# A change to a kernel

A Trainium2 kernel in raw Bass. Each change is traced through the code before it is run; then its result is given, and at the end why.

## The kernel

This version passes the check below. Parts that the changes do not touch are left out, as marked.

~~~python
from contextlib import ExitStack
import numpy as np
import concourse.bass as bass
from concourse import mybir
F32 = mybir.dt.float32
BF16 = mybir.dt.bfloat16
F32R = mybir.dt.float32r
I32 = mybir.dt.int32
ALU = mybir.AluOpType
ACT = mybir.ActivationFunctionType
AX_X = mybir.AxisListType.X
P = 128
S = 2048
E = 128
NT = S // P
NB = S // 512
# ... lines 17 to 28 left out
NE = 8
# ... lines 30 to 32 left out
HD = DI // MH
CONV = 4
INTER = 344
RE = 16
# ... lines 37 to 72 left out
class Core:
    def __init__(self, nc):
        self.nc, self.sems = nc, []
    def sem(self, name):
        self.sems.append(self.nc.alloc_semaphore(name=name))
        return self.sems[-1]
# ... lines 79 to 82 left out
    def sb(self, ctx, name, shape, dt=F32, side=None):
        return ctx.enter_context(self.nc.sbuf_tensor(name, shape, dt, side=side))
    def w(self, name, rows=P):
        a, b = W_COLS[name]
        if a >= W_LATER:
            return self.W2[0:rows, a - W_LATER:b - W_LATER]
        return self.W[0:rows, a:b]
# ... lines 90 to 95 left out
    def k(self, name):
        a, b = K_COLS[name]
        return self.K[:, a:b]
# ... lines 99 to 106 left out
    zeroed = g.sem("cleared")
# ... lines 108 to 133 left out
def front_stage(g, pre, wq, wk, bq, bk, first, rope, tail=None, eps=1e-5):
    nc = g.nc
    with ExitStack() as ctx:
        cut = g.sb(ctx, pre + "cut", [P, 2, 512], I32)
        if tail:
            wo, bo = tail
            Y = g.sb(ctx, pre + "Y0", [P, NT, E])
            A = g.sb(ctx, pre + "A0", [P, 2, 4, E])
            AT = g.sb(ctx, pre + "AT0", [P, 2, 512])
            inv = g.sb(ctx, pre + "inv0", [P, NB, 4 * H])
            st = g.sb(ctx, pre + "stats0", [P, NB, 4, 6])
            mv = g.sb(ctx, pre + "mean_var0", [P, NB, 4, 2])
            var = g.sb(ctx, pre + "var0", [P, NB, 4])
            rstd = g.sb(ctx, pre + "rstd0", [P, NB, 4])
            nb = g.sb(ctx, pre + "minus_mean0", [P, NB, 4])
# ... lines 149 to 152 left out
        ps = ctx.enter_context(nc.psum_tensor(pre + "front_ps", [P, 8, 512], F32))
        S_ = lambda name: g.sem(pre + name)
        sel_clear, sel_in, v_ones = S_("k_spread_clear"), S_("k_spread_in"), S_("v_ones")
        xt_ps, xt_sb, xrt_ps, xrt_sb = S_("xt_ps"), S_("xt_sb"), S_("xrt_ps"), S_("xrt_sb")
# ... lines 157 to 163 left out
        blk = lambda t, b: t[:, 4 * b:4 * b + 4, :]
        four = lambda v: v.rearrange("p (q e) -> p q e", e=E)
        cols = lambda b: slice(512 * b, 512 * b + 512)
        turned, source = (g.OT[:, 0, :], g.XQ) if rope else (g.XQ, g.XQ)
# ... lines 168 to 184 left out
        with nc.Block() as block:
# ... lines 186 to 213 left out
            def _(pe):
                def open_slot(one):
                    k = items.index(one)
                    if k >= len(banks):
                        kind, b = items[k - len(banks)]
# ... lines 219 to 238 left out
                def project(one):
                    bank = open_slot(one)
                    kind, b = one
# ... lines 242 to 294 left out
            def _(act):
# ... lines 296 to 303 left out
                def high(one):
                    kind, b = one
# ... lines 306 to 340 left out
            def _(dve):
                def split(one):
                    kind, b = one
# ... lines 344 to 356 left out
                stats = Count(stepped)
# ... lines 358 to 412 left out
        self.before = stream[:cuts[0]]
# ... lines 414 to 424 left out
        for st in range(len(self.steps)):
# ... lines 426 to 437 left out
        elif one[0] in ("query", "turn", "exp", "spread", "value", "late"):
# ... lines 439 to 479 left out
def attention_stage(g, pre, causal, wq, wv, bq, bv):
# ... lines 481 to 484 left out
    with ExitStack() as ctx:
# ... lines 486 to 499 left out
        cleared = g.sem(pre + "shift_cleared")
        max_ps, max_read = g.sem(pre + "max_scores"), g.sem(pre + "max_scores_read")
        folded, split = g.sem(pre + "maxima_folded"), g.sem(pre + "maxima_split")
        ring_ps, ring_read = g.sem(pre + "ring_filled"), g.sem(pre + "ring_read")
        q_shifted = g.sem(pre + "queries_shifted")
        pv_done, ot_done = g.sem(pre + "pv_done"), g.sem(pre + "ot_done")
        late_full, late_cut, late_low = g.sem(pre + "late_full"), g.sem(pre + "late_cut"), g.sem(pre + "late_low")
        tokens = g.OT[:, 0, :] if causal else g.XQ
# ... lines 508 to 522 left out
        with nc.Block() as block:
            @block.gpsimd
            def _(pool):
                pool.memset(shift[:].bitcast(F32), 0.0).then_inc(cleared, 1)
                for u in range(len(units)):
# ... lines 528 to 530 left out
                    for jp in range(2):
                        pool.tensor_tensor(q_shift[:, u % 2, jp, :], q_open[:, u % 2, jp, :].bitcast(F32),
                                           shift_row[:, u % 2, :], ALU.add).then_inc(q_shifted, 1)
            @block.tensor
            def _(pe):
# ... lines 536 to 572 left out
                def turn(one):
# ... lines 574 to 577 left out
                    if u == 0:
                        pe.wait_ge(cleared, 1)
# ... lines 580 to 638 left out
                def sums(st):
# ... lines 640 to 644 left out
                    pe.wait_ge(ring_read, plan.exp_at[("exp", st, HG - 1)] + 1)
# ... lines 646 to 670 left out
            def _(act):
                def copy_out(u):
                    i, n = units[u]
                    act.wait_ge(pv_done, plan.first[u] + plan.key_tiles(u))
                    nc.scalar.copy(g.OT[:, n, 512 * i:512 * i + 512], psO[:]).then_inc(ot_done, 1)
                for r, one in enumerate(plan.act_work):
# ... lines 677 to 696 left out
                    if one[0] == "query":
# ... lines 698 to 700 left out
                        nc.scalar.copy(q_open[:, u % 2, jp, :], ps2[:, r % RING, :]).then_inc(ring_read, 1)
                        continue
                    if one[0] == "turn":
# ... lines 704 to 706 left out
                        nc.scalar.copy(shift_row[:, u % 2, :], ps2[:, r % RING, :]).then_inc(ring_read, 1)
                        continue
                    _, st, j = one
                    u, s = steps[st]
                    lo = low(u, s)
                    if st >= 2 and j == 0:
                        act.wait_ge(pv_done, st - 1)
                    nc.scalar.activation(probs[:, st % 2, j, lo:512], bank(r)[:, lo:512],
                                         ACT.Exp, scale=SCALE).then_inc(ring_read, 1)
# ... lines 716 to 719 left out
            def _(dve):
                dve.wait_ge(cleared, 1)
# ... lines 722 to 756 left out
class Count:
    def __init__(self, sem):
        self.sem, self.n = sem, 0
    def up(self, ins):
        ins.then_inc(self.sem, 1)
        self.n += 1
        return self.n
def token_stats(dve, src, st, mv, var, eps, stepped, var_done):
    for i in range(4):
        at = stepped.up(dve.bn_stats(st[:, i, :], src[:, i, :]))
    dve.wait_ge(stepped.sem, at)
    for i in range(4):
        at = stepped.up(dve.bn_aggr(mv[:, i, :], st[:, i, :]))
    dve.wait_ge(stepped.sem, at)
    dve.tensor_scalar(var, mv[:, :, 1], eps, None, ALU.add).then_inc(var_done, 1)
def minus_mean(dve, mv, rstd, nb, ready):
    dve.scalar_tensor_tensor(out=nb, in0=mv[:, :, 0], scalar=-1.0, in1=rstd, op0=ALU.mult,
                             op1=ALU.mult).then_inc(ready, 1)
def apply_norm(nc, dst, src, rstd, nb, done):
# ... lines 776 to 784 stand in the diff
        inv = g.sb(ctx, pre + "inv", [P, NB, 4 * H])
        st = g.sb(ctx, pre + "stats", [P, 3, NB, 4, 6])
        mv = g.sb(ctx, pre + "mean_var", [P, 3, NB, 4, 2])
        var = g.sb(ctx, pre + "var", [P, 3, NB, 4])
        rstd = g.sb(ctx, pre + "rstd", [P, 3, NB, 4])
        nb = g.sb(ctx, pre + "minus_mean", [P, 3, NB, 4])
        ps = ctx.enter_context(nc.psum_tensor(pre + "tail_ps", [P, 8, 512], F32))
        bias_in, rstd1, affine = g.sem(pre + "bias_in"), g.sem(pre + "rstd1"), g.sem(pre + "ln1_affine")
        o_ps, inv_done, a_done = g.sem(pre + "o_ps"), g.sem(pre + "inv_done"), g.sem(pre + "a_done")
        at_ps, at_sb, wo_ps = g.sem(pre + "at_ps"), g.sem(pre + "at_sb"), g.sem(pre + "wo_ps")
        y_done, stepped = g.sem(pre + "y_done"), g.sem(pre + "stats_step")
        var1, nb1, applied1 = g.sem(pre + "var1"), g.sem(pre + "minus_mean1"), g.sem(pre + "applied1")
        X1T = g.sb(ctx, "e2_X1T", [P, NB, 512])
        gates = g.sb(ctx, "e2_gates", [P, NT, NE])
        left = g.sb(ctx, "e2_left", [P, 8, NE])
        mark = g.sb(ctx, "e2_mark", [P, 8, NE])
        pick = g.sb(ctx, "e2_pick", [P, 2, 8, NE])
        best = g.sb(ctx, "e2_best", [P, 8])
        first = g.sb(ctx, "e2_first", [P, 8])
# ... lines 804 to 825 stand in the diff
        row4 = lambda name: over_tiles(g.r(name), 4)
        with nc.Block() as block:
            @block.sync
# ... lines 829 to 834 stand in the diff
                    if b:
                        pe.wait_ge(a_done, b)
                    for i in range(4):
                        t = 4 * b + i
                        for n in range(NG):
                            mm = pe.transpose(ps[:, i, P * n:P * n + P], g.OT[:, n, P * t:P * t + P], g.k("ident"))
                    mm.then_inc(o_ps, 1)
                def turn(b):
# ... lines 843 to 845 left out
                    for i in range(4):
                        mm = pe.transpose(ps[:, 4, P * i:P * i + P], A[:, b % 2, i, :], g.k("ident"))
                    mm.then_inc(at_ps, 1)
                def project(b):
# ... lines 850 to 852 left out
                    for i in range(4):
                        mm = pe.matmul(ps[:, 5, P * i:P * i + P], AT[:, b % 2, P * i:P * i + P], g.w(wo),
# ... lines 855 to 862 left out
                def turn_x1(b):
                    pe.wait_ge(affine, 2 * b + 2)
                    if b:
                        pe.wait_ge(xt_sb, b)
                    for i in range(4):
                        mm = pe.transpose(ps[:, 6, P * i:P * i + P], g.X1[:, 4 * b + i, :], g.k("ident"))
                    mm.then_inc(xt_ps, 1)
                def gate(b):
                    pe.wait_ge(xt_sb, b + 1)
                    if b == 0:
                        pe.wait_ge(y_done, NB)
                        pe.wait_ge(w2_in, 16)
                    for i in range(4):
                        mm = pe.matmul(ps[:, 5 - b // 2, NE * (4 * (b % 2) + i):NE * (4 * (b % 2) + i) + NE], X1T[:, b, P * i:P * i + P],
                                       g.w("fg"), start=True, stop=True)
                    mm.then_inc(logits, 1)
                def turn_comb(b):
                    pe.wait_ge(comb_done, b // 2 + 1)
                    if b:
                        pe.wait_ge(ct_sb, b)
                    else:
                        pe.wait_ge(xt_sb, NB)
                    for i in range(4):
                        mm = pe.transpose(ps[0:NE, 6, P * i:P * i + P], comb[:, 4 * b + i, :], g.k("ident"))
                    mm.then_inc(ct_ps, 1)
                def biases(b):
# ... lines 889 to 929 stand in the diff
                        pe.wait_ge(ut_sb, b)
                    else:
                        pe.wait_ge(ct_sb, NB)
# ... lines 933 to 949 stand in the diff
            def _(pool):
                half4 = g.half[:, 0:4]
                def power(x, b, var_done, done):
                    pool.wait_ge(var_done, b + 1)
                    pool.tensor_tensor(rstd[:, x, b, :], var[:, x, b, :], half4, ALU.pow).then_inc(done, 1)
                for b in range(NB):
                    pool.tensor_tensor(blk(g.Y, b), blk(g.X, b), row4(bo), ALU.add).then_inc(bias_in, 1)
                for k in range(NB + 1):
                    if k < NB:
                        power(0, k, var1, rstd1)
                    if k:
                        b = k - 1
                        pool.wait_ge(applied1, 4 * b + 4)
                        pool.tensor_tensor(blk(g.X1, b), blk(g.X1, b), row4("ln1w"), ALU.mult).then_inc(affine, 1)
                        pool.wait_ge(affine, 2 * b + 1)
                        pool.tensor_tensor(blk(g.X1, b), blk(g.X1, b), row4("ln1b"), ALU.add).then_inc(affine, 1)
                pool.memset(g.UT[:, 0:CONV - 1], 0.0).then_inc(ut_clear, 1)
                for b in range(NB):
                    pool.wait_ge(bias_in, NB)
                    pool.tensor_tensor(blk(g.X, b), blk(g.X, b), row4("ln2b"), ALU.add).then_inc(resid, 1)
                for b in range(NB):
                    power(1, b, var2, rstd2)
                    pool.wait_ge(applied2, 4 * b + 4)
                    pool.tensor_tensor(blk(g.Y, b), blk(g.Y, b), row4("ln2w"), ALU.mult).then_inc(affine2, 1)
# ... lines 974 to 990 stand in the diff
                    act.wait_ge(at_ps, b + 1)
                    nc.scalar.copy(AT[:, b % 2, :], ps[:, 4, :]).then_inc(at_sb, 1)
                def apply1(b):
                    act.wait_ge(nb1, b + 1)
                    apply_norm(nc, blk(g.X1, b), blk(g.Y, b), rstd[:, 0, b, :], nb[:, 0, b, :], applied1)
                def copy_x1t(b):
                    act.wait_ge(xt_ps, b + 1)
                    nc.scalar.copy(X1T[:, b, :], ps[:, 6, :]).then_inc(xt_sb, 1)
                def exponent(h):
                    act.wait_ge(shifted, h + 1)
                    nc.scalar.activation(gates[:, 8 * h:8 * h + 8], gates[:, 8 * h:8 * h + 8], ACT.Exp).then_inc(exps, 1)
                def copy_ct(b):
# ... lines 1003 to 1028 stand in the diff
                    nc.scalar.activation(g.UT[:, at:at + 512], ps[:, 6, :], ACT.Identity, scale=g.c("mnorm")).then_inc(ut_sb, 1)
                copy_at(0)
                copy_at(1)
                for b in range(NB):
                    apply1(b)
                    if b + 2 < NB:
                        copy_at(b + 2)
                    if b:
# ... lines 1037 to 1060 stand in the diff
            def _(dve):
                stats = Count(stepped)
                def normalized(b):
                    dve.wait_ge(o_ps, b + 1)
                    if b >= 2:
                        dve.wait_ge(at_ps, b - 1)
                    slots = ps[:, 0:4, :].rearrange("p q (h w) -> p (q h) w", w=32)
                    dve.reciprocal(inv[:, b, :], slots[:, :, D]).then_inc(inv_done, 1)
                    dve.wait_ge(inv_done, b + 1)
                    dve.tensor_tensor(A[:, b % 2].rearrange("p q (h d) -> p (q h) d", d=D), slots[:, :, 0:D],
                                      over_cols(inv[:, b, :], D), ALU.mult).then_inc(a_done, 1)
                def residual(b):
                    dve.wait_ge(wo_ps, b + 1)
                    dve.wait_ge(bias_in, b + 1)
                    dve.tensor_tensor(blk(g.Y, b), blk(g.Y, b), four(ps[:, 5, :]), ALU.add).then_inc(y_done, 1)
                    dve.wait_ge(y_done, b + 1)
                    token_stats(dve, blk(g.Y, b), st[:, 0, b], mv[:, 0, b], var[:, 0, b, :], eps, stats, var1)
                def mean1(b):
                    dve.wait_ge(rstd1, b + 1)
                    minus_mean(dve, mv[:, 0, b], rstd[:, 0, b, :], nb[:, 0, b, :], nb1)
# ... lines 1081 to 1091 left out
                def gate_scores(h):
                    gt = gates[:, 8 * h:8 * h + 8]
                    dve.wait_ge(logits, 2 * h + 2)
                    dve.tensor_tensor(gt, ps[:, 5 - h, 0:8 * NE].rearrange("p (t e) -> p t e", e=NE),
                                      over_tiles(g.r("fgb"), 8), ALU.add).then_inc(logits_read, 1)
                    dve.wait_ge(logits_read, h + 1)
                    then(dve.tensor_reduce(best[:], gt, AX_X, ALU.max))
                    dve.tensor_tensor(gt, gt, over_cols(best[:], NE), ALU.subtract).then_inc(shifted, 1)
                def gate_choice(h):
                    gt = gates[:, 8 * h:8 * h + 8]
                    dve.wait_ge(exps, h + 1)
                    then(dve.tensor_reduce(first[:], gt, AX_X, ALU.add))
                    then(dve.reciprocal(best[:], first[:]))
                    then(dve.tensor_tensor(gt, gt, over_cols(best[:], NE), ALU.mult))
                    left_now = gt
                    for i in range(2):
                        then(dve.tensor_reduce(best[:], left_now, AX_X, ALU.max))
                        then(dve.tensor_tensor(mark[:], left_now, over_cols(best[:], NE), ALU.is_equal))
                        then(dve.tensor_tensor(mark[:], mark[:], over_tiles(g.k("rank"), 8), ALU.mult))
                        then(dve.tensor_reduce(first[:], mark[:], AX_X, ALU.max))
                        then(dve.tensor_tensor(pick[:, i], mark[:], over_cols(first[:], NE), ALU.is_equal))
                        if i == 0:
                            then(dve.scalar_tensor_tensor(out=left[:], in0=pick[:, 0], scalar=-2.0, in1=gt,
                                                          op0=ALU.mult, op1=ALU.add))
                            left_now = left[:]
# ... lines 1117 to 1135 stand in the diff
                    dve.wait_ge(rstd2, b + 1)
# ... lines 1137 to 1164 stand in the diff
                stats3(NB - 1)
                mean3(NB - 1)
def state_space_stage(g, m):
    nc = g.nc
    C = NT
    ITEMS, COPY_B, COPY_C, X0, X1, T_X0, Z0, T_X1, Z1, T_B = 9, 0, 1, 2, 3, 4, 5, 6, 7, 8
    with ExitStack() as ctx:
        sb = lambda name, shape: g.sb(ctx, "mx_" + name, shape)
# ... lines 1173 to 1191 left out
        ps = ctx.enter_context(nc.psum_tensor("mx_ps", [P, 8, 512], F32))
        S_ = lambda name: g.sem("mx_" + name)
# ... lines 1194 to 1201 left out
        cleared, carried, state_done = S_("state_cleared"), S_("carried"), S_("state")
        y_ps, y_scaled, y_sum, y_out = S_("y_ps"), S_("y_scaled"), S_("y_sum"), S_("y_out")
# ... lines 1204 to 1210 left out
        with nc.Block() as block:
# ... lines 1212 to 1222 left out
            def _(pe):
# ... lines 1224 to 1240 left out
                def gate(n, half):
                    bank = slot(n, (Z0, Z1)[half])
                    for i in range(2):
                        t = U0 + P * (4 * n + 2 * half + i)
                        mm = pe.matmul(bank[:, DI * i:DI * i + DI], g.UT[:, t:t + P], g.w("mzdt")[:, 0:DI],
                                       start=True, stop=True)
                    mm.then_inc(ring_ps, 1)
# ... lines 1248 to 1278 left out
                def outputs(c):
# ... lines 1280 to 1291 left out
                    else:
                        pe.wait_ge(cleared, 1)
                    pe.matmul(y_bank(c)[:, DI:2 * DI], xbc[:, n % 2, 3, P * i:P * i + P], states[:, c % 4, :],
                              start=True, stop=True).then_inc(y_ps, 1)
# ... lines 1296 to 1341 left out
            def _(act):
                def copy_pad(n, x):
                    act.wait_ge(ring_ps, ITEMS * n + x + 1)
                    nc.scalar.copy(pad[:, x, U0 + 512 * n:U0 + 512 * n + 512], ring(ITEMS * n + x)).then_inc(ring_read, 1)
# ... lines 1346 to 1354 left out
                def skips(n, x):
                    k = ITEMS * n + (T_X0, T_X1)[x]
                    act.wait_ge(xd_done, 2 * n + x + 1)
                    if n >= 2:
                        act.wait_ge(y_ps, 4 * (n - 2) + 4)
                    for h in range(2):
                        src = ring(k).rearrange("p (t c) -> p t c", c=P)[:, :, HD * h:HD * h + HD]
                        at = 2 * x + h
                        ins = nc.scalar.activation(skip[:, n % 2, :, HD * at:HD * at + HD], src, ACT.Copy,
                                                   scale=g.r("dskip")[:, at:at + 1])
# ... lines 1365 to 1372 left out
                def copy_b(n):
# ... lines 1374 to 1377 left out
                    nc.scalar.copy(btok[:, n % 2].rearrange("p t c -> p (t c)"), ring(k)).then_inc(ring_read, 1)
                def spread_a(c):
                    if c >= 4:
                        act.wait_ge(d_ps, c - 3)
                    for h in range(MH):
                        nc.scalar.activation(al[:, c % 4, h, :], g.k("upto"), ACT.Copy,
                                             scale=a[:, c, h:h + 1]).then_inc(al_done, 1)
                def exponent(c):
                    act.wait_ge(d_ps, c + 1)
                    if c >= 8:
                        act.wait_ge(y_ps, c - 7)
                    nc.scalar.activation(seg[:, c % 8].rearrange("p h i -> p (h i)"), d_bank(c), ACT.Exp).then_inc(exp_done, 1)
# ... lines 1390 to 1433 left out
            def _(dve):
# ... lines 1435 to 1437 left out
                def convolve(n, x):
# ... lines 1439 to 1441 left out
                    if n >= 2:
                        dve.wait_ge(sc_ps, 4 * (n - 2) + 4)
                        dve.wait_ge(y_ps, 4 * (n - 2) + 4)
# ... lines 1445 to 1453 left out
                def values(n, x):
                    k = ITEMS * n + (T_X0, T_X1)[x]
                    dve.wait_ge(ring_ps, k + 1)
                    if n >= 2:
                        dve.wait_ge(y_ps, 4 * (n - 2) + 4)
                    scale = dt[:, 4 * n:4 * n + 4, 2 * x:2 * x + 2].unsqueeze(3).to_broadcast([P, 4, 2, HD])
                    dve.tensor_tensor(heads2(xd[:, n % 2], x), ring(k).rearrange("p (t h w) -> p t h w", t=4, h=2), scale,
                                      ALU.mult).then_inc(xd_done, 1)
                def decayed(n):
# ... lines 1463 to 1467 left out
                    scale = decay[:, 1, 4 * n:4 * n + 4, :].rearrange("p t h -> p (t h)")
# ... lines 1469 to 1480 left out
                def carry_on(c):
                    if c == 0:
                        dve.wait_ge(cleared, 1)
# ... lines 1484 to 1489 left out
                    if c >= 3:
                        dve.wait_ge(y_ps, c - 2)
                    dve.tensor_tensor(states[:, (c + 1) % 4, :], carry[:], s_bank(c)[:, P:P + DI], ALU.add)\
                       .then_inc(state_done, 1)
                def finish(c):
                    n, i = c // 4, c % 4
                    dve.wait_ge(y_ps, c + 1)
# ... lines 1497 to 1501 left out
                    dve.tensor_tensor(y, y, y_bank(c)[:, 0:DI], ALU.add).then_inc(y_sum, 1)
# ... lines 1503 to 1507 left out
                dve.memset(states[:, 0, :], 0.0).then_inc(cleared, 1)
# ... lines 1509 to 1551 left out
def mixer_tail_stage(g, m, out, eps=1e-5, eps_rms=1e-6):
# ... lines 1553 to 1557 left out
    with ExitStack() as ctx:
# ... lines 1559 to 1565 left out
        st = g.sb(ctx, "t3_stats", [P, 2, NB, 4, 6])
        mv = g.sb(ctx, "t3_mean_var", [P, 2, NB, 4, 2])
        var = g.sb(ctx, "t3_var", [P, 2, NB, 4])
        rstd = g.sb(ctx, "t3_rstd", [P, 2, NB, 4])
        nb = g.sb(ctx, "t3_minus_mean", [P, 2, NB, 4])
# ... lines 1571 to 1578 left out
        c_all = g.sb(ctx, "t3_c_all", [P, 2, RE, 512])
        hid = g.sb(ctx, "t3_hid", [P, 2, 512])
        prod = g.sb(ctx, "t3_prod", [P, 2, 512])
        ps = ctx.enter_context(nc.psum_tensor("t3_ps", [P, 8, 512], F32))
        A, B = ps[:, 6, :], ps[:, 7, :]
        S_ = lambda x: g.sem("t3_" + x)
        squares, sums_in, rms_done = S_("squares"), S_("mean_squares"), S_("rms")
        turned, xs_sb, o_ps, y_done, xy_done = S_("xs_turned"), S_("xs_copied"), S_("out_ps"), S_("y"), S_("x_plus_y")
        squares2, sums2, rms2 = S_("squares2"), S_("mean_squares2"), S_("rms2")
        scaled, n_ps, n_sb = S_("scaled"), S_("n_turned"), S_("n_copied")
# ... lines 1589 to 1592 left out
        c_out, c_in = S_("c_stored"), [S_("c_spread%d" % n) for n in range(4)]
# ... lines 1594 to 1596 left out
        blk = lambda t, b: t[:, 4 * b:4 * b + 4, :]
        four = lambda v: v.rearrange("p (q e) -> p q e", e=E)
        with nc.Block() as block:
# ... lines 1600 to 1622 left out
            def _(pool):
                half4 = g.half[:, 0:4]
                def power(dst, src, due, b, done):
                    pool.wait_ge(due, b + 1)
                    pool.tensor_tensor(dst, src, half4, ALU.pow).then_inc(done, 1)
# ... lines 1628 to 1645 left out
            def _(pe):
# ... lines 1647 to 1668 left out
                def gate_up(b, n):
# ... lines 1670 to 1676 left out
                    pe.matmul(A[0:r, :], g.w("mg")[:, P * n:P * n + r], NTt[:], start=True, stop=True).then_inc(gate_ps, 1)
# ... lines 1678 to 1714 left out
                def products(b, x):
# ... lines 1716 to 1720 left out
                    pe.matmul(ps[:, k % 2, :], xw("gate", e), XT[:, b % 2, :], start=True, stop=True).then_inc(gu_ps, 1)
# ... lines 1722 to 1769 left out
            def _(act):
# ... lines 1771 to 1776 left out
                def copy_xs(b):
                    for n in range(2):
                        act.wait_ge(turned, 2 * b + n + 1)
                        if b and n == 0:
                            act.wait_ge(o_ps, b)
                        nc.scalar.activation(xsT[:, n, :], (A, B)[n], ACT.Identity, scale=g.c("mssm", n)).then_inc(xs_sb, 1)
# ... lines 1783 to 1791 left out
                def copy_n(b):
                    act.wait_ge(n_ps, b + 1)
                    nc.scalar.activation(NTt[:], B, ACT.Identity, scale=g.c("mpost")).then_inc(n_sb, 1)
                def silu3(b, n):
# ... lines 1796 to 1799 left out
                    nc.scalar.activation(hid3[0:r, n, :], A[0:r, :], ACT.Silu).then_inc(acted3, 1)
# ... lines 1801 to 1803 left out
                def copy_x(b):
# ... lines 1805 to 1807 left out
                    nc.scalar.copy(XT[:, b % 2, :], B).then_inc(x_sb, 1)
                def sigmoid(b):
# ... lines 1810 to 1812 left out
                    nc.scalar.activation(score[:].rearrange("p t e -> p (t e)"), A[:, 0:4 * RE], ACT.Sigmoid).then_inc(sig, 1)
# ... lines 1814 to 1819 left out
                def copy_out(b):
# ... lines 1821 to 1823 left out
                    nc.scalar.copy(outT[:], ps[:, 5, :]).then_inc(out_sb, 1)
# ... lines 1825 to 1865 left out
            def _(dve):
                stats = Count(stepped)
                routing = Count(routed)
                def mean_squares(b):
                    dve.wait_ge(squares, 4 * b + 4)
                    dve.tensor_scalar(ss[:, 0, b, :], ss[:, 0, b, :], 1.0 / DI, eps_rms, ALU.mult, ALU.add).then_inc(sums_in, 1)
                def residual(b):
                    dve.wait_ge(o_ps, b + 1)
                    dve.wait_ge(rms_done, b + 1)
                    for i in range(4):
                        dve.scalar_tensor_tensor(out=g.Y[:, 4 * b + i, :], in0=A[:, P * i:P * i + P],
                                                 scalar=rms[:, 0, b, i:i + 1], in1=g.X[:, 4 * b + i, :],
                                                 op0=ALU.mult, op1=ALU.add).then_inc(y_done, 1)
                def mean_squares2(b):
                    dve.wait_ge(squares2, 4 * b + 4)
                    dve.tensor_scalar(ss[:, 1, b, :], ss[:, 1, b, :], 1.0 / E, eps_rms, ALU.mult, ALU.add).then_inc(sums2, 1)
                def scale(b):
                    dve.wait_ge(rms2, b + 1)
                    dve.wait_ge(y_done, 4 * b + 4)
                    if b:
                        dve.wait_ge(n_ps, b)
                    dve.tensor_tensor(normed[:], blk(g.Y, b), over_cols(rms[:, 1, b, :], E), ALU.mult).then_inc(scaled, 1)
# ... lines 1888 to 1892 left out
                def add_mlp(b):
                    dve.wait_ge(down3, b + 1)
                    dve.wait_ge(xy_done, b + 1)
                    dve.tensor_tensor(blk(g.Y, b), blk(g.Y, b), four(A), ALU.add).then_inc(sum_done, 1)
                    dve.wait_ge(sum_done, b + 1)
                    token_stats(dve, blk(g.Y, b), st[:, 0, b], mv[:, 0, b], var[:, 0, b, :], eps, stats, var1)
                def mean(b):
# ... lines 1900 to 1918 left out
                def copy_c(b):
                    dve.wait_ge(c_turned, b + 1)
                    if b >= 2:
                        dve.wait_ge(c_out, 16 * (b - 1))
                    dve.tensor_copy(cT[:, b % 2, :], B[0:RE, :]).then_inc(c_sb, 1)
                def hidden(b, x):
# ... lines 1925 to 1936 left out
                    if (x - 1) % 4 == 0:
                        dve.wait_ge(c_in[(x - 1) // 4], 16 * b + 16)
                    if k >= 2:
                        dve.wait_ge(down, k - 1)
                    dve.tensor_tensor(h, p, c_all[:, b % 2, order[x], :], ALU.mult).then_inc(h_done, 1)
                def finish(b):
                    dve.wait_ge(back, b + 1)
                    dve.tensor_tensor(blk(g.Y, b), blk(g.X, b), four(A), ALU.add).then_inc(fin, 1)
# ... lines 1945 to 1959 left out
                for b in range(NB):
                    c = b + 1
                    for x in range(NX):
# ... lines 1963 to 1981 left out
                        if x == 10:
                            mean(c)
# ... lines 1984 to 1991 left out
def layers(nc, aps, out):
    with ExitStack() as ctx:
        g = Core(nc)
        g.aps = aps
        g.X = g.sb(ctx, "X", [P, NT, E])
# ... lines 1997 to 2003 left out
        g.half = g.sb(ctx, "minus_half", [P, NT])
# ... lines 2005 to 2007 left out
        def attention(pre, causal, wq, wk, wv, bq, bk, bv, tail=None):
            with ExitStack() as actx:
                g.QP = g.sb(actx, pre + "QP", [P, 2, S], F32R)
                g.VA = g.sb(actx, pre + "VA", [P, NT, V_ROW])
# ... lines 2012 to 2014 left out
                    g.k_spread = g.sb(lctx, pre + "k_spread", [P, 2, NP * P], F32R)
                    front_stage(g, pre, wq, wk, bq, bk, NB - 1 if causal else 0, causal, tail)
                attention_stage(g, pre, causal, wq, wv, bq, bv)
        with ExitStack() as octx:
            g.OT = g.sb(octx, "OT", [P, NG, S], side="right")
            attention("a_", False, "wq", "wk", "wv", "bq", "bk", "bv")
            attention("f_", True, "fq", "fk", "fv", "fbq", "fbk", "fbv", ("wo", "bo"))
            g.W2 = g.sb(ctx, "W2", [P, W_N - W_LATER])
# ... lines 2023 to 2028 stand in the diff
        with ExitStack() as mctx:
            m = Mamba()
            m.xs = g.sb(mctx, "m_xs", [P, NT, DI])
            state_space_stage(g, m)
            with ExitStack() as xctx:
                g.XW = g.sb(xctx, "experts_w", [P, X_N])
                g.c_rows = nc.dram_tensor("c_rows", (NB, RE, 512), F32, kind="Internal").ap()
                g.experts_in = g.sem("experts_in")
                mixer_tail_stage(g, m, out)
def host_layout(inputs):
# ... lines 2039 to 2044 left out
    parts = {
        "wq": f[a + "Wq"], "wk": f[a + "Wk"], "wv": f[a + "Wv"], "wo": f[a + "Wo"],
        "fq": fw[0:E].T, "fk": fw[E:2 * E].T, "fv": fw[2 * E:].T, "fo": f["L0_ffn_out_proj_w"].T,
        "fg": f["L0_ffn_gate_w"].T, "fe": f["L0_ffn_expert_w"].transpose(2, 0, 1).reshape(E, NE * E),
# ... lines 2049 to 2062 left out
    rows = {
        "bv": f[a + "bv"], "bo": f[a + "bo"], "fbv": fb[2 * E:], "fbo": f["L0_ffn_out_proj_b"],
# ... lines 2065 to 2069 left out
    experts = {
        "gate": stack("w_gate", "shared_gate_w", (2, 0, 1)), "up": stack("w_up", "shared_up_w", (2, 0, 1)),
# ... lines 2072 to 2111 left out
~~~

## The check

Each version is built for the chip and then run in the instruction-level simulator with its race detector on. The run must end, and the outputs must be finite and agree with the reference within bounds. A version can fail by a data race, a semaphore race, a deadlock, NaN or inf, wrong values, a read of memory that it has not written, or a refusal by the build. The simulator fills memory that was never written with NaN and refuses most reads of bytes that still belong to an earlier tile.

## Change 1, to the kernel above

~~~diff
--- before.py
+++ after.py
@@ -776,9 +776,8 @@
     for i in range(4):
         nc.scalar.activation(dst[:, i, :], src[:, i, :], ACT.Identity, scale=rstd[:, i:i + 1],
                              bias=nb[:, i:i + 1]).then_inc(done, 1)
-def attention_tail_stage(g, pre, wo, bo, eps=1e-5):
+def attention_tail_stage(g, pre, wo, bo, eps=1e-5, eps_rms=1e-6):
     nc = g.nc
-    DVE_E, ACT_E = 4, NE - 4
     with ExitStack() as ctx:
         A = g.sb(ctx, pre + "A", [P, 2, 4, E])
         AT = g.sb(ctx, pre + "AT", [P, 2, 512])
@@ -804,22 +803,25 @@
         comb = g.sb(ctx, "e2_comb", [P, NT, NE])
         combT = g.sb(ctx, "e2_combT", [NE, 2, 512])
         eb = g.sb(ctx, "e2_eb", [NE, E])
-        scaled = A
+        c_all = g.sb(ctx, "e2_c_all", [P, 2, NE, 512])
+        hid = g.sb(ctx, "e2_hid", [P, 3, 512])
+        yT = g.sb(ctx, "e2_yT", [P, 2, 512])
         eb_in, w2_in = g.sem("e2_bias_in"), g.sem("later_weights_in")
         xt_ps, xt_sb, logits = g.sem("e2_xt_ps"), g.sem("e2_xt_sb"), g.sem("e2_logits")
         gate_step, shifted, exps, comb_done = (g.sem("e2_" + x) for x in ("gate_step", "shifted", "exps", "comb"))
         logits_read = g.sem("e2_logits_read")
         ct_ps, ct_sb, bias_ps = g.sem("e2_ct_ps"), g.sem("e2_ct_sb"), g.sem("e2_bias_ps")
-        e_ps, e_added, e_scaled = g.sem("e2_expert_ps"), g.sem("e2_expert_added"), g.sem("e2_expert_scaled")
-        s_added, moe = g.sem("e2_scaled_added"), g.sem("e2_moe")
+        c_out, c_in = g.sem("e2_comb_stored"), [g.sem("e2_comb_spread%d" % n) for n in range(4)]
+        hid_done, hid_used = g.sem("e2_hid"), g.sem("e2_hid_used")
+        yt_sb, y_ps, moe = g.sem("e2_yT"), g.sem("e2_y_ps"), g.sem("e2_moe")
         var2, nb2, applied2, rstd2 = (g.sem("ln2_" + x) for x in ("var", "minus_mean", "applied", "rstd"))
         affine2, resid = g.sem("ln2_affine"), g.sem("ln2_resid")
-        ms = g.sb(ctx, "u_mean_square", [P, NB, 4])
-        u_scale = g.sb(ctx, "u_scale", [P, NB, 4])
+        v3 = g.sb(ctx, "u_var", [P, NB, 2, 4])
+        r3 = g.sb(ctx, "u_rstd", [P, NB, 2, 4])
         u_nb = g.sb(ctx, "u_minus_mean", [P, NB, 4])
         U = g.sb(ctx, "u_tokens", [P, 2, 4, E])
-        ms_step, u_scaled, u_mean, u_done, ut_ps, ut_sb, ut_clear = (g.sem("u_" + x) for x in (
-            "step", "scale", "mean", "tokens", "turned", "copied", "cleared"))
+        u_var, u_mean, u_done, ut_ps, ut_sb, ut_clear = (g.sem("u_" + x) for x in (
+            "var", "mean", "tokens", "turned", "copied", "cleared"))
         var3, nb3, applied3, rstd3 = (g.sem("l2n_" + x) for x in ("var", "minus_mean", "applied", "rstd"))
         blk = lambda t, b: t[:, 4 * b:4 * b + 4, :]
         four = lambda v: v.rearrange("p (q e) -> p q e", e=E)
@@ -829,6 +831,15 @@
             def _(sp):
                 sp.dma_start(g.W2[:], g.aps["weights"][:, W_LATER:W_N]).then_inc(w2_in, 16)
                 sp.dma_start(eb[:], g.aps["expert_b"]).then_inc(eb_in, 16)
+                for b in range(NB):
+                    sp.wait_ge(ct_sb, b + 1)
+                    sp.dma_start(g.e2_rows[b], combT[:, b % 2, :]).then_inc(c_out, 16)
+                    sp.wait_ge(c_out, 16 * b + 16)
+                    if b >= 2:
+                        sp.wait_ge(hid_done, NE * (b - 1))
+                    for half in range(2):
+                        sp.dma_start(c_all[:, b % 2, 4 * half:4 * half + 4, :],
+                                     g.e2_rows[b, 4 * half:4 * half + 4].partition_broadcast(P)).then_inc(c_in[2 * (b % 2) + half], 16)
             @block.tensor
             def _(pe):
                 def heads(b):
@@ -889,41 +900,22 @@
                     pe.wait_ge(ct_sb, b + 1)
                     if b == 0:
                         pe.wait_ge(eb_in, 16)
-                    else:
-                        pe.wait_ge(moe, b)
-                    for i in range(4):
-                        mm = pe.matmul(ps[:, 7, P * i:P * i + P], combT[:, b % 2, P * i:P * i + P], eb[:],
-                                       start=(i == 0), stop=False)
-                    mm.then_inc(bias_ps, 1)
-                def expert(t):
-                    if t == 0:
                         pe.wait_ge(a_done, NB)
-                    if t == 2:
-                        pe.wait_ge(logits_read, 2)
-                    if t >= 3:
-                        pe.wait_ge(e_added, DVE_E * (t - 2))
-                    for half in range(2):
-                        if t >= 3 and half:
-                            pe.wait_ge(e_scaled, ACT_E * (t - 2))
-                        pe.matmul(ps[:, 2 * (t % 3) + half, :], X1T[:, t // 4, P * (t % 4):P * (t % 4) + P],
-                                  g.w("fe")[:, 512 * half:512 * half + 512],
-                                  start=True, stop=True).then_inc(e_ps, 1)
-                def add_scaled(t):
-                    i = t % 4
-                    pe.wait_ge(e_scaled, ACT_E * (t + 1))
-                    for e in range(ACT_E):
-                        mm = pe.matmul(ps[:, 7, P * i:P * i + P], g.k("ident"), scaled[:, t % 2, e, :],
-                                       start=False, stop=(i == 3 and e == ACT_E - 1))
-                    mm.then_inc(s_added, 1)
-                for b in range(NB):
-                    turn_x1(b)
-                    if b:
-                        gate(b - 1)
-                gate(NB - 1)
-                expert(0)
-                expert(1)
-                turn_comb(0)
-                expert(2)
+                    elif b >= 2:
+                        pe.wait_ge(yt_sb, b - 1)
+                    pe.matmul(ps[:, b % 2, :], eb[:], combT[:, b % 2, :], start=True, stop=False).then_inc(bias_ps, 1)
+                def expert(b, e):
+                    k = NE * b + e
+                    pe.wait_ge(hid_done, k + 1)
+                    pe.matmul(ps[:, b % 2, :], g.w("fe")[:, P * e:P * e + P], hid[:, k % 3, :],
+                              start=False, stop=(e == NE - 1)).then_inc(hid_used, 1)
+                def turn_y(b):
+                    pe.wait_ge(yt_sb, b + 1)
+                    if b >= 2:
+                        pe.wait_ge(moe, b - 1)
+                    for i in range(4):
+                        mm = pe.transpose(ps[:, 2 + b % 2, P * i:P * i + P], yT[:, b % 2, P * i:P * i + P], g.k("ident"))
+                    mm.then_inc(y_ps, 1)
                 def turn_u(b):
                     pe.wait_ge(u_done, 4 * b + 4)
                     if b:
@@ -933,17 +925,25 @@
                     for i in range(4):
                         mm = pe.transpose(ps[:, 6, P * i:P * i + P], U[:, b % 2, i, :], g.k("ident"))
                     mm.then_inc(ut_ps, 1)
-                for t in range(NT):
-                    b, i = t // 4, t % 4
-                    if i == 0:
-                        biases(b)
-                    if i == 2 and b >= 2:
-                        turn_u(b - 2)
-                    if i == 1 and b + 1 < NB:
-                        turn_comb(b + 1)
-                    add_scaled(t)
-                    if t + 3 < NT:
-                        expert(t + 3)
+                for b in range(NB):
+                    turn_x1(b)
+                    if b:
+                        gate(b - 1)
+                gate(NB - 1)
+                turn_comb(0)
+                turn_comb(1)
+                for b in range(NB):
+                    biases(b)
+                    for e in range(NE):
+                        expert(b, e)
+                        if e == 1 and b:
+                            turn_y(b - 1)
+                        if e == 3 and b + 2 < NB:
+                            turn_comb(b + 2)
+                        if e == 5 and b == NB - 1:
+                            turn_u(0)
+                turn_y(NB - 1)
+                turn_u(1)
                 turn_u(NB - 2)
                 turn_u(NB - 1)
             @block.gpsimd
@@ -974,17 +974,9 @@
                     pool.wait_ge(affine2, 2 * b + 1)
                     pool.wait_ge(resid, b + 1)
                     pool.tensor_tensor(blk(g.Y, b), blk(g.Y, b), blk(g.X, b), ALU.add).then_inc(affine2, 1)
-                    power(2, b, var3, rstd3)
-                    pool.wait_ge(rstd3, b + 1)
-                    pool.tensor_tensor(ms[:, b, :], mv[:, 2, b, :, 1], rstd[:, 2, b, :], ALU.mult).then_inc(ms_step, 1)
-                    pool.wait_ge(ms_step, 4 * b + 1)
-                    pool.tensor_tensor(ms[:, b, :], ms[:, b, :], rstd[:, 2, b, :], ALU.mult).then_inc(ms_step, 1)
-                    pool.wait_ge(ms_step, 4 * b + 2)
-                    pool.tensor_scalar(ms[:, b, :], ms[:, b, :], 1e-6, None, ALU.add).then_inc(ms_step, 1)
-                    pool.wait_ge(ms_step, 4 * b + 3)
-                    pool.tensor_tensor(ms[:, b, :], ms[:, b, :], half4, ALU.pow).then_inc(ms_step, 1)
-                    pool.wait_ge(ms_step, 4 * b + 4)
-                    pool.tensor_tensor(u_scale[:, b, :], ms[:, b, :], rstd[:, 2, b, :], ALU.mult).then_inc(u_scaled, 1)
+                    pool.wait_ge(u_var, b + 1)
+                    pool.tensor_tensor(r3[:, b].rearrange("p x t -> p (x t)"), v3[:, b].rearrange("p x t -> p (x t)"),
+                                       g.half[:, 0:8], ALU.pow).then_inc(rstd3, 1)
             @block.scalar
             def _(act):
                 def copy_at(b):
@@ -1003,26 +995,23 @@
                     act.wait_ge(ct_ps, b + 1)
                     if b >= 2:
                         act.wait_ge(bias_ps, b - 1)
+                        act.wait_ge(c_out, 16 * (b - 1))
                     nc.scalar.copy(combT[:, b % 2, :], ps[0:NE, 6, :]).then_inc(ct_sb, 1)
-                def scale(t):
-                    act.wait_ge(e_ps, 2 * t + 2)
-                    if t % 8 == 0:
-                        act.wait_ge(comb_done, t // 8 + 1)
-                    if t >= 2:
-                        act.wait_ge(s_added, t - 1)
-                    for e in range(ACT_E):
-                        nc.scalar.activation(scaled[:, t % 2, e, :], ps[:, 2 * (t % 3) + 1, P * e:P * e + P], ACT.Copy,
-                                             scale=comb[:, t, DVE_E + e:DVE_E + e + 1]).then_inc(e_scaled, 1)
+                def copy_y(b):
+                    act.wait_ge(hid_used, NE * b + NE)
+                    if b >= 2:
+                        act.wait_ge(y_ps, b - 1)
+                    nc.scalar.copy(yT[:, b % 2, :], ps[:, b % 2, :]).then_inc(yt_sb, 1)
                 def apply2(b):
                     act.wait_ge(nb2, b + 1)
                     apply_norm(nc, blk(g.Y, b), blk(g.Y, b), rstd[:, 1, b, :], nb[:, 1, b, :], applied2)
                 def apply3(b):
                     act.wait_ge(nb3, b + 1)
-                    apply_norm(nc, blk(g.X, b), blk(g.Y, b), rstd[:, 2, b, :], nb[:, 2, b, :], applied3)
+                    apply_norm(nc, blk(g.X, b), blk(g.Y, b), r3[:, b, 0, :], nb[:, 2, b, :], applied3)
                     act.wait_ge(u_mean, b + 1)
                     if b >= 2:
                         act.wait_ge(ut_ps, b - 1)
-                    apply_norm(nc, U[:, b % 2], blk(g.Y, b), u_scale[:, b, :], u_nb[:, b, :], u_done)
+                    apply_norm(nc, U[:, b % 2], blk(g.Y, b), r3[:, b, 1, :], u_nb[:, b, :], u_done)
                 def copy_ut(b):
                     act.wait_ge(ut_ps, b + 1)
                     at = CONV - 1 + 512 * b
@@ -1037,24 +1026,23 @@
                         copy_x1t(b - 1)
                 copy_x1t(NB - 1)
                 exponent(0)
+                copy_ct(0)
+                copy_ct(1)
+                exponent(1)
                 for b in range(NB):
-                    for i in range(4):
-                        if b == 0 and i == 0:
-                            copy_ct(0)
-                        scale(4 * b + i)
-                        if b == 0 and i == 0:
-                            exponent(1)
-                        if i == 0 and b >= 2:
-                            apply3(b - 2)
-                        if i == 1 and b:
-                            apply2(b - 1)
-                        if i == 1 and b + 1 < NB:
-                            copy_ct(b + 1)
-                        if i == 3 and b >= 2:
-                            copy_ut(b - 2)
-                apply2(NB - 1)
+                    if b + 2 < NB:
+                        copy_ct(b + 2)
+                    if b:
+                        apply2(b - 1)
+                    if b == NB - 1:
+                        copy_ut(0)
+                    copy_y(b)
+                    if b >= 2:
+                        apply3(b - 2)
+                copy_ut(1)
                 apply3(NB - 2)
                 copy_ut(NB - 2)
+                apply2(NB - 1)
                 apply3(NB - 1)
                 copy_ut(NB - 1)
             @block.vector
@@ -1117,19 +1105,18 @@
                     then(dve.tensor_tensor(pick[:, 0], pick[:, 0], pick[:, 1], ALU.add))
                     dve.tensor_tensor(comb[:, 8 * h:8 * h + 8], pick[:, 0], gt, ALU.mult).then_inc(comb_done, 1)
                     dve.wait_ge(comb_done, h + 1)
-                def experts(t):
-                    dve.wait_ge(e_ps, 2 * t + 1)
-                    for e in range(DVE_E):
-                        if e:
-                            dve.wait_ge(e_added, DVE_E * t + e)
-                        dve.scalar_tensor_tensor(
-                            out=g.Y[:, t, :], in0=ps[:, 2 * (t % 3), P * e:P * e + P],
-                            scalar=comb[:, t, e:e + 1], in1=(g.Y if e else g.X1)[:, t, :],
-                            op0=ALU.mult, op1=ALU.add).then_inc(e_added, 1)
+                def product(b, e):
+                    k = NE * b + e
+                    if e % 4 == 0:
+                        dve.wait_ge(c_in[2 * (b % 2) + e // 4], 16 * (b // 2) + 16)
+                    if k == 0:
+                        dve.wait_ge(xt_sb, NB)
+                    if k >= 3:
+                        dve.wait_ge(hid_used, k - 2)
+                    dve.tensor_tensor(hid[:, k % 3, :], X1T[:, b, :], c_all[:, b % 2, e, :], ALU.mult).then_inc(hid_done, 1)
                 def mixture(b):
-                    dve.wait_ge(s_added, 4 * b + 4)
-                    dve.wait_ge(e_added, DVE_E * (4 * b + 4))
-                    dve.tensor_tensor(blk(g.Y, b), blk(g.Y, b), four(ps[:, 7, :]), ALU.add).then_inc(moe, 1)
+                    dve.wait_ge(y_ps, b + 1)
+                    dve.tensor_tensor(blk(g.Y, b), blk(g.X1, b), four(ps[:, 2 + b % 2, :]), ALU.add).then_inc(moe, 1)
                     dve.wait_ge(moe, b + 1)
                     token_stats(dve, blk(g.Y, b), st[:, 1, b], mv[:, 1, b], var[:, 1, b, :], eps, stats, var2)
                 def mean2(b):
@@ -1137,28 +1124,29 @@
                     minus_mean(dve, mv[:, 1, b], rstd[:, 1, b, :], nb[:, 1, b, :], nb2)
                 def stats3(b):
                     dve.wait_ge(affine2, 2 * b + 2)
-                    token_stats(dve, blk(g.Y, b), st[:, 2, b], mv[:, 2, b], var[:, 2, b, :], eps, stats, var3)
+                    token_stats(dve, blk(g.Y, b), st[:, 2, b], mv[:, 2, b], v3[:, b, 0, :], eps, stats, var3)
+                    dve.tensor_scalar(v3[:, b, 1, :], mv[:, 2, b, :, 1], 1.0 + eps_rms, eps * eps_rms,
+                                      ALU.mult, ALU.add).then_inc(u_var, 1)
                 def mean3(b):
                     dve.wait_ge(rstd3, b + 1)
-                    minus_mean(dve, mv[:, 2, b], rstd[:, 2, b, :], nb[:, 2, b, :], nb3)
-                    dve.wait_ge(u_scaled, b + 1)
-                    minus_mean(dve, mv[:, 2, b], u_scale[:, b, :], u_nb[:, b, :], u_mean)
+                    minus_mean(dve, mv[:, 2, b], r3[:, b, 0, :], nb[:, 2, b, :], nb3)
+                    minus_mean(dve, mv[:, 2, b], r3[:, b, 1, :], u_nb[:, b, :], u_mean)
                 gate_scores(0)
                 gate_choice(0)
+                gate_scores(1)
+                gate_choice(1)
                 for b in range(NB):
-                    for i in range(4):
-                        experts(4 * b + i)
-                        if i == 0 and b:
+                    for e in range(NE):
+                        product(b, e)
+                        if e == 3 and b:
                             mixture(b - 1)
-                        if i == 0 and b >= 2:
+                        if e == 5 and b:
+                            mean2(b - 1)
+                        if e == 1 and b >= 2:
+                            stats3(b - 2)
+                        if e == 4 and b >= 2:
                             mean3(b - 2)
-                        if i == 1 and b:
-                            mean2(b - 1)
-                        if b == 0 and i == 0:
-                            gate_scores(1)
-                            gate_choice(1)
-                        if i == 3 and b:
-                            stats3(b - 1)
+                stats3(NB - 2)
                 mixture(NB - 1)
                 mean3(NB - 2)
                 mean2(NB - 1)
@@ -2023,6 +2011,7 @@
             g.UT = g.sb(ctx, "UT", [P, CONV - 1 + S])
             g.X1 = g.sb(octx, "X1", [P, NT, E])
             g.Y = g.sb(octx, "f_Y", [P, NT, E])
+            g.e2_rows = nc.dram_tensor("e2_rows", (NB, NE, 512), F32, kind="Internal").ap()
             attention_tail_stage(g, "f_", "fo", "fbo")
         g.recycle()
         g.Y = g.sb(ctx, "Y", [P, NT, E])
~~~

### Trace

1. The diff, in order.
- The signature gains `eps_rms`; `DVE_E, ACT_E` go.
- Buffers: `scaled` goes. `c_all` [P,2,8,512], `hid` [P,3,512] and `yT` [P,2,512] arrive. `v3`, `r3` replace `ms`, `u_scale`.
- Semaphores: the `e_*`, `s_added`, `ms_step`, `u_scaled` names go. `c_out`, four `c_in`, `hid_done`, `hid_used`, `yt_sb`, `y_ps`, `u_var` arrive.
- SP: stores `combT` to `e2_rows`, then broadcasts it into `c_all`.
- PE: `biases` and `expert` accumulate in banks 0/1, `turn_y` writes banks 2/3, and the order is new.
- Pool: one `pow` over 8 columns replaces five steps.
- ACT: `copy_y`, a `c_out` wait, r3 scales, new order.
- DVE: `product`, a new `mixture`, `stats3`, `mean3`, new order.
- `layers`: a DRAM tensor `e2_rows` (NB,NE,512).

2. Leftover names. Old users of `scaled`, `e_ps`, `e_added`, `ms` and `u_scale` are all in removed lines. `half4` still serves `power(0..)` and `power(1..)`. `var3` is still incremented and nobody waits on it, which is harmless.

3. Space. New bytes per partition: c_all 32768, hid 6144, yT 4096, about 42 KiB. Visible neighbours: X, Y, X1, UT about 8 KiB each; A, AT, U, combT 4 KiB each; X1T 8 KiB. The 64 columns of `inv` (16 slots in each of four banks) imply NG = 4, so OT is 32 KiB. Together about 135 KiB, against roughly 208 KiB usable. The widths of W, W2, K and the rows are left out, so the total cannot be closed, but more than 70 KiB remains for them.

4. SP. For b=0: wait `ct_sb` 1, store, `c_out` 16, then two loads on `c_in[0]`, `c_in[1]`. b=1 uses `c_in[2]`, `c_in[3]`. b=2 waits `hid_done` 8, then reuses `c_in[0..1]` towards 32. Can a later DMA meet an earlier wait? The Trainium skill's DMA page warns that in-flight DMAs sharing a semaphore can mix counts. Products of b=0 wait for 16, and all eight finish before the b=2 loads issue, so no mixing. On `c_out`, each store is waited for before the next store issues, so ACT's `16 * (b - 1)` (16 at b=2, 32 at b=3) names one finished store. The DRAM read follows its store through that wait.

5. combT slot reuse. `copy_ct(2)` overwrites slot 0, read by `biases(0)` and store 0. It waits `bias_ps` 1 and `c_out` 16. `copy_ct(3)` waits 2 and 32. Both readers are covered.

6. hid ring of 3. Product k=3 rewrites slot 0 and waits `hid_used` 1, so expert 0 is done. k=13 waits 11, experts 0..10. k=31 waits 29, experts 0..28; slot 31%3=1 was used by 28. Expert k waits `hid_done` k+1. Covered. `X1T` is read after `xt_sb` 4.

7. Banks. Banks 0..3 held the `heads` output, read by DVE under `a_done`; `biases(0)` waits `a_done` NB, and later PE writes follow in the queue. `biases(2)` waits `yt_sb` 1 and `biases(3)` waits 2, the copies of the same bank. `turn_y(2)` waits `moe` 1 for bank 2, and `turn_y(3)` waits 2. Gate logits lie in banks 5 and 4, which nothing new writes. Bank 6 passes from `turn_comb` to `turn_u` under `ct_sb` NB.

8. Accumulation. `start=True` on the bias matmul clears the bits of its whole bank on the written quadrants. Are other groups open there? Between `biases(b)` and `expert(b,7)` come only `turn_y` (bank 2 or 3), `turn_comb` and `turn_u` (bank 6). The Trainium skill's PSUM page ties the clearing to one bank, so the sum survives. Every expert matmul covers the same 128 x 512 output.

9. Orientation. lhsT `eb` [8,128] with rhs `combT` [8,512] gives features by tokens. `fe` columns P*e are input by output, from `transpose(2, 0, 1)`, and hid is input by token. The result matches the old sum, with comb multiplied into x before a linear map. `turn_y` returns tokens by features; `mixture` adds X1, as the old first expert did. All eight comb rows map to `c_all` index e through the two halves. `g.w("fe")` was awaited by `w2_in` in `gate(0)`, and `eb` by `eb_in`.

10. yT. `copy_y(2)` waits `y_ps` 1 before rewriting slot 0; `copy_y(b)` waits `hid_used` 8b+8, the end of its group.

11. Norm arithmetic. Old: (var·r² + 1e-6)^-0.5 · r with r² = 1/(var+eps). That equals (var·(1+1e-6) + eps·1e-6)^-0.5, exactly the constants in `tensor_scalar`. `v3[:, b]` is 8 contiguous values; `g.half` is [P, NT], 16 columns. Its fill is left out, so whether columns 4 to 7 hold -0.5 rests on unseen lines, though its name and width suggest a full fill.

12. Does Pool see `v3[:, b, 0]`? It waits only on `u_var`, raised by the following DVE instruction. The Trainium skill states VectorE's queue is strict FIFO and, in its DRAIN section, that the next op normally waits for the pipe to empty. The same section warns against unsynchronised same-engine read-after-write, but the second op reads `mv`, already awaited by `stepped`, not v3. The later instruction's completion therefore stands for the earlier write. This rests on in-order completion and is the thinnest edge here.

13. Other r3 and U edges. ACT reads r3 after `nb3`, whose DVE producer waited `rstd3`; `u_nb` follows `u_mean`. `U[b%2]` still waits `ut_ps` b-1.

14. Opening of the loops. DVE runs scores and choice 0, then 1. ACT does `exponent(0)`, ct 0, ct 1, `exponent(1)`. `turn_comb(1)` needs only `comb_done` 1 and `ct_sb` 1, which `copy_ct(0)` gives, so ACT reaches `exponent(1)`. PE's gates all precede `turn_comb(0)`, so `logits` reaches 4. No cycle. The second half reuses the scratch `best` and `first` only after the `comb_done` wait.

15. b=0 and b=1. PE runs four experts, then `turn_comb(2)`; ACT `copy_ct(2)`, `copy_y(0)` at `hid_used` 8. PE at b=1: e0, e1, `turn_y(0)`. DVE: p0..p3, then `mixture(0)`; it needs only products up to p1. Then `turn_comb(3)` after e3 has `ct_sb` 3. `mean2(0)` after p5 needs `rstd2` 1 from Pool, which depends on `mixture(0)`. ACT `apply2(0)`, then `copy_y(1)`.

16. b=2. `turn_y(1)` needs `copy_y(1)`, behind `apply2(0)`, already possible. `stats3(0)` needs `affine2` 2, after `apply2(0)`. Pool then passes `u_var` 1, raises `rstd3`, and moves to `power(1, 1)`. `mixture(1)`, `mean3(0)`, `mean2(1)` follow in that order. ACT: `apply2(1)`, `copy_y(2)`, `apply3(0)`.

17. b=3 and the end. `turn_y(2)` follows `copy_y(2)`. `turn_u(0)` after e5 needs `u_done` 4 from `apply3(0)`, ahead of ACT's `copy_ut(0)`. ACT's `apply2(2)` needs `mean2(2)`, after p5 and `mixture(2)`; PE can supply that without ACT's later work. Then `copy_ut(0)`, PE e6 and e7, `copy_y(3)`, `apply3(1)`. Tail: PE `turn_y(3)`, `turn_u(1)`, matching `copy_ut(1)`; DVE `stats3(2)`, `mixture(3)`, `mean3(2)` free `apply3(2)`; then `copy_ut(2)`, `apply2(3)`, Pool, `stats3(3)`, `mean3(3)`, `apply3(3)`, `copy_ut(3)`. No cycle.

18. Y and X. `mixture(b)` overwrites Y, last read by `apply1`; the chain `affine`, `xt_ps`, `xt_sb` NB orders it. X is rewritten by `apply3(b)` after `affine2` 2b+2, through stats and `nb3`.

19. Weighing. No fault was found. The riskiest new access is the broadcast reload of `c_all` slot b%2, closed by `sp.wait_ge(hid_done, NE * (b - 1))` with the `c_in` counts. Residual doubt lies in the `u_var` edge, the unseen weight widths and the unseen `half` fill. The forecast is a pass.

Verdict before the run: it passes the check (chance of passing: 87 in 100).

### Result

The version passed the check. It also gave the right result on a Trainium2 chip.

## Why change 1 passed

A near version failed with a semaphore race:

~~~text
SemaphoreRace: SP (I-16788) increments semaphore 197:e2_comb_spread0 from 16 to 32 and is not ordered after DVE (I-17484)'s wait for it >= 16, which can be met by SP (I-16783) (incremented it to 16) and also by this update: on hardware the wait may pass after either.
~~~

From that version to this one:

~~~diff
--- before.py
+++ after.py
@@ -812,5 +812,5 @@
         logits_read = g.sem("e2_logits_read")
         ct_ps, ct_sb, bias_ps = g.sem("e2_ct_ps"), g.sem("e2_ct_sb"), g.sem("e2_bias_ps")
-        c_out, c_in = g.sem("e2_comb_stored"), [g.sem("e2_comb_spread%d" % n) for n in range(2)]
+        c_out, c_in = g.sem("e2_comb_stored"), [g.sem("e2_comb_spread%d" % n) for n in range(4)]
         hid_done, hid_used = g.sem("e2_hid"), g.sem("e2_hid_used")
         yt_sb, y_ps, moe = g.sem("e2_yT"), g.sem("e2_y_ps"), g.sem("e2_moe")
@@ -840,5 +840,5 @@
                     for half in range(2):
                         sp.dma_start(c_all[:, b % 2, 4 * half:4 * half + 4, :],
-                                     g.e2_rows[b, 4 * half:4 * half + 4].partition_broadcast(P)).then_inc(c_in[half], 16)
+                                     g.e2_rows[b, 4 * half:4 * half + 4].partition_broadcast(P)).then_inc(c_in[2 * (b % 2) + half], 16)
             @block.tensor
             def _(pe):
@@ -1109,5 +1109,5 @@
                     k = NE * b + e
                     if e % 4 == 0:
-                        dve.wait_ge(c_in[e // 4], 16 * b + 16)
+                        dve.wait_ge(c_in[2 * (b % 2) + e // 4], 16 * (b // 2) + 16)
                     if k == 0:
                         dve.wait_ge(xt_sb, NB)
~~~

The fragile place is the completion count of the broadcasts into `c_all`. `if b >= 2: sp.wait_ge(hid_done, NE * (b - 1))` holds nothing back at b=1, so SP may issue that block's loads while the b=0 loads are in flight and before DVE has waited for them.

In the near version both blocks used `c_in[half]`. The message shows this on `e2_comb_spread0`: SP raises it from 16 to 32, unordered after DVE's wait for 16. The sizes match the b=0 wait and the b=1 load.

Here `c_in[2 * (b % 2) + half]` gives each slot and half its own semaphore, and DVE waits for `16 * (b // 2) + 16`. Blocks 0 and 2 share a pair, but the b=2 loads need `hid_done` 8, which comes after both b=0 waits and all eight products. Blocks 1 and 3 share the other pair, and b=3 needs `hid_done` 16.

The message names the missing order after the wait; the checker would also accept an increment ordered after the increments that the wait counted, and the b=1 load has neither order. The Trainium skill's DMA page gives the chip's rule: two DMAs in flight on one semaphore can meet a wait for the first one's count before the first has fully landed, and it advises one semaphore per in-flight slot. The near version on a chip: not run.

The trace in hindsight. The forecast was right. Step 4 decided it: it separates the pairs and orders their reuse by `hid_done` 8. It did not say that b=1 is unguarded, which is why two semaphores fail.

Step 1, "replaces five steps": six Pool operations go, `power(2, b, var3, rstd3)` and five more.

Step 3, "Together about 135 KiB": the listed buffers sum to about 130 KiB (42 + 32 + 16 + 8 + 32); the room left is larger.

Step 3 rested on unseen weight widths and step 11 on the unseen fill of `g.half`. The simulator pass settles that both suffice, and that its checker accepts the `u_var` edge of step 12. The correct chip run is one observation of that edge, not proof of completion order.

To carry over. When DMAs fill a double buffer, check whether the second slot's load is ordered after the first slot's wait or after the increments that this wait counts; if it is ordered after neither, give each in-flight slot its own semaphore and check that its reuse is ordered after the earlier wait or after the increments that the wait counted.
